# A change to a kernel

A Trainium2 kernel in raw Bass. Each change is traced through the code before it is run; then its result is given, and at the end why.

## The inputs

From the reference program:

~~~python
kernel_name = 'mk_metaformer_d2_conv_nhwc256_r4_9fd320'
~~~

The reference program's inputs, by name, type and shape:

~~~text
x: float32 [32, 16, 16, 64]
L0_conv_w_qkv: float32 [64, 768]
L0_conv_pos_emb: float32 [15, 15]
L0_conv_w_out: float32 [256, 64]
L0_conv_b_out: float32 [64]
L0_ffn_gate_w: float32 [64, 16]
L0_ffn_gate_b: float32 [16]
L0_ffn_w1: float32 [16, 64, 128]
L0_ffn_w2: float32 [16, 64, 128]
L0_ffn_w3: float32 [16, 128, 64]
L1_conv_w1: float32 [64]
L1_conv_b1: float32 [1]
L1_conv_w2: float32 [64]
L1_conv_b2: float32 [1]
L1_conv_w3: float32 [64]
L1_conv_b3: float32 [1]
L1_ffn_router_w: float32 [8, 64]
L1_ffn_w1: float32 [8, 682, 64]
L1_ffn_w2: float32 [8, 64, 682]
L1_ffn_w3: float32 [8, 682, 64]
~~~

## The kernel

This version passes the check below. Parts that the changes do not touch are left out, as marked.

~~~python
from contextlib import ExitStack
import concourse.bass as bass
from concourse import mybir
F32 = mybir.dt.float32
F32R = mybir.dt.float32r
U32 = mybir.dt.uint32
I32 = mybir.dt.int32
BF16 = mybir.dt.bfloat16
ALU = mybir.AluOpType
ACT = mybir.ActivationFunctionType
AX = mybir.AxisListType
P = 128
C = 64
IMAGES = 32
WIN = 64
HEADS, HEAD_DIM = 8, 32
INNER = HEADS * HEAD_DIM
TILES = IMAGES * 2
# ... lines 19 to 21 left out
SUBS = 2
KEPT = 4
ROWS = SUBS * P
# ... lines 25 to 33 left out
        self.sem, self.per = sems.take(name), per
    def count(self, n, k=None):
        value = n * self.per + (self.per if k is None else k)
        return max(value, 0) if isinstance(value, int) else value
def stand_alone(eng, spare):
    eng.sem_inc(spare.sem, 1)
def columns(x, n, width):
    return x[:, bass.ds(n * width, width)]
def attention_phase(nc, mem, ins, X, moe):
    with ExitStack() as route_ctx:
        bank = route_ctx.enter_context(nc.psum_tensor("xt_ps", [P, 512], F32))
        route = routing(nc, route_ctx, mem, ins, X, moe, bank)
        attend(nc, mem, ins, X, moe, route, bank)
def attend(nc, mem, ins, X, moe, route, xt_ps):
    with ExitStack() as ctx:
        def sb(name, shape, dt=F32):
            return ctx.enter_context(nc.sbuf_tensor(name, shape, dt))
        def pb(name):
            return ctx.enter_context(nc.psum_tensor(name, [P, 512], F32))
        def sig(name, per=1):
            return Signal(mem["sems"], nc, "at_" + name, per)
        ident = mem["ident"]
        b_out = sb("b_out_sb", [P, 2 * C])
        wq_t = sb("wq_t_sb", [HEAD_DIM, HEADS * C])
        wk_t2 = sb("wk_t2_sb", [HEAD_DIM, HEADS * 2 * C])
        wv_blk = sb("wv_blk_sb", [P, 2 * INNER])
        w_out = sb("w_out_sb", [P, 2, C])
        rel_bias = sb("rel_bias_sb", [P, WIN])
        mask = sb("mask_sb", [P, 2, WIN])
        bias = sb("bias_sb", [P, 2, WIN])
        a_blk = sb("a_blk", [P, HEADS, P])
        stats = sb("stats", [P, 2, 6])
        mean_var = sb("mean_var", [P, 2, 2])
# ... lines 67 to 82 stand in the diff
        u_ps, v_ps = [pb("u_ps0"), pb("u_ps1")], pb("v_ps")
        s_ps = [pb("s_ps0"), pb("s_ps1")]
# ... lines 85 to 90 stand in the diff
        xn_done = sig("xn_done", 2)
# ... lines 92 to 100 stand in the diff
        biased = sig("biased", 2)
# ... lines 102 to 112 stand in the diff
        x_added = sig("x_added")
        LOADS = [(X, "x"), (b_out, "b_out2"), (wq_t, "wq_t"), (wk_t2, "wk_t2"), (wv_blk, "wv_blk"),
                 (w_out, "w_out"), (rel_bias, "rel_bias"), (mask, "mask"), (ident, "ident")]
        with nc.Block() as block:
# ... lines 117 to 121 left out
            @block.gpsimd
            def _(pool):
# ... lines 124 to 131 stand in the diff
                for u in range(2):
                    nc.vector.tensor_tensor(bias[:, u], rel_bias[:], mask[:, u], ALU.add)
        with nc.Block() as block:
            @block.tensor
            def _(pe):
                for g in range(2):
                    for h in range(4):
                        head = 4 * g + h
                        last = nc.tensor.matmul(u_ps[g][:, h * C:(h + 1) * C],
                                                wk_t2[:, head * 2 * C:(head + 1) * 2 * C],
                                                wq_t[:, head * C:(head + 1) * C], start=True, stop=True)
                    last.then_inc(a_made.sem, 1)
            @block.vector
            def _(dve):
                for g in range(2):
                    dve.wait_ge(a_made.sem, g + 1)
                    for v in range(2):
                        rows = slice(v * C, (v + 1) * C)
                        nc.vector.tensor_copy(a_blk[rows, 4 * g:4 * g + 4, rows],
                                              u_ps[g][rows, 0:4 * C].rearrange("p (h c) -> p h c", h=4))
        def dve_stats(dve, n, i):
            dve.wait_ge(rstd_done.sem, rstd_done.count(n - 1))
            x = columns(X, n, 2 * C)
# ... lines 155 to 161 left out
        def pool_rstd(pool, n, i):
            pool.wait_ge(stats_done.sem, stats_done.count(n))
            nc.gpsimd.tensor_tensor(var_eps[:], mean_var[:, :, 1], mem["eps6"][:, 0:2], ALU.add
                                    ).then_inc(rstd_done.sem, 1)
            pool.wait_ge(xn_done.sem, xn_done.count(n - 1))
            nc.gpsimd.tensor_tensor(minus_mean[:], mean_var[:, :, 0], mem["minus_one"][:, 0:2], ALU.mult
# ... lines 168 to 172 left out
            nc.gpsimd.tensor_tensor(shift[:], minus_mean[:], rstd[:], ALU.mult).then_inc(rstd_done.sem, 1)
        def act_norm(act, n, i):
            act.wait_ge(rstd_done.sem, rstd_done.count(n))
            act.wait_ge(xt_done.sem, xt_done.count(n - 2))
            x = columns(X, n, 2 * C)
# ... lines 178 to 180 left out
        def pool_bias(pool, n):
            pool.wait_ge(xn_done.sem, xn_done.count(n))
            stand_alone(pool, spare)
            x = columns(X, n, 2 * C)
            nc.gpsimd.tensor_tensor(x, x, b_out[:], ALU.add).then_inc(x_biased.sem, 1)
        def pool_shift(pool, n, u):
            pool.wait_ge(max_done.sem, max_done.count(n, u + 1))
            nc.gpsimd.tensor_tensor(t_sb[u][:], t_sb[u][:],
                                    row_max[:, u, :].unsqueeze(2).to_broadcast([P, HEADS, WIN]),
                                    ALU.subtract).then_inc(shifted.sem, 1)
        def pe_front(pe, n, i, part):
            if part == 0:
                pe.wait_ge(xn_done.sem, xn_done.count(n))
# ... lines 194 to 214 stand in the diff
        def pe_back(pe, n, i, part):
            if part in (0, 1):
                u = part
                pe.wait_ge(exp_done.sem, exp_done.count(n, u + 1))
                pe.wait_ge(ot_kept.sem, ot_kept.count(n - 1))
                pe.wait_ge(x_added.sem, x_added.count(n - 1))
                for g in range(4):
                    last = nc.tensor.transpose(pt_ps[u][:, g * P:(g + 1) * P],
                                               prob[i][u][:, g * P:(g + 1) * P], ident[:])
                last.then_inc(pt_done.sem, 1)
            if part in (2, 3):
                u = part - 2
                pe.wait_ge(pt_kept.sem, pt_kept.count(n, u + 1))
# ... lines 228 to 236 stand in the diff
                for u in range(2):
                    for half in range(2):
                        last = nc.tensor.transpose(pt_ps[0][:, (2 * u + half) * P:(2 * u + half + 1) * P],
                                                   on_sb[u][:, half * P:(half + 1) * P], ident[:])
                last.then_inc(ot_done.sem, 1)
            if part == 5:
                pe.wait_ge(ot_kept.sem, ot_kept.count(n))
                for v in range(2):
                    for half in range(2):
                        last = nc.tensor.matmul(pt_ps[1][:, v * C:(v + 1) * C],
# ... lines 247 to 257 stand in the diff
            nc.scalar.activation(u_sb[:, 4 * g:4 * g + 4].rearrange("p h t -> p (h t)"), u_ps[g][:],
                                 ACT.Copy).then_inc(u_kept.sem, 1)
# ... lines 260 to 266 stand in the diff
            act.wait_ge(pt_done.sem, pt_done.count(n, u + 1))
            act.wait_ge(o_done.sem, o_done.count(n - 1))
            nc.scalar.activation(pt_sb[u][:], pt_ps[u][:], ACT.Copy).then_inc(pt_kept.sem, 1)
        def act_keep_ot(act, n):
            act.wait_ge(ot_done.sem, ot_done.count(n))
            act.wait_ge(y_done.sem, y_done.count(n - 1))
            nc.scalar.activation(ot_sb[:].rearrange("p hv u t -> p u hv t"),
# ... lines 274 to 298 stand in the diff
            nc.vector.scalar_tensor_tensor(out=t_sb[u][:], in0=s_ps[u][:].rearrange("p (h t) -> p h t", h=HEADS),
                                           scalar=SCALE, in1=bias[:, u].unsqueeze(1).to_broadcast([P, HEADS, WIN]),
                                           op0=ALU.mult, op1=ALU.add).then_inc(biased.sem, 1)
# ... lines 302 to 325 stand in the diff
            x = columns(X, n, 2 * C)
            nc.vector.tensor_tensor(x, pt_ps[1][:, 0:2 * C], x, ALU.add).then_inc(x_added.sem, 1)
        def has(m):
            return not isinstance(m, int) or 0 <= m < IMAGES
# ... lines 330 to 339 left out
        def pe_step(pe, k, j):
# ... lines 341 to 348 left out
            if has(m - 1):
# ... lines 350 to 355 stand in the diff
                    pe_back(pe, m - 1, 1 - i, part)
# ... lines 357 to 369 left out
        def act_step(act, k, j):
            m, i, unit = units(k, j)
# ... lines 372 to 382 stand in the diff
                act_norm(act, m + 1, 1 - i)
# ... lines 384 to 392 left out
            if at := unit(6):
                moe.w_up.act_hi(act, *at)
        def dve_step(dve, k, j):
# ... lines 396 to 398 left out
            if has(m + 1):
                dve_stats(dve, m + 1, 1 - i)
# ... lines 401 to 408 stand in the diff
                route.dve_choose(dve, at[0], at[1])
# ... lines 410 to 425 stand in the diff
                route.dve_room(dve, at[1], at[2])
# ... lines 427 to 509 left out
class Front:
    def __init__(self, nc, ctx, mem, X, prefix, eps, bank=None):
        def sb(name, shape, dt=F32):
            return ctx.enter_context(nc.sbuf_tensor(prefix + name, shape, dt))
        def sig(name, per):
            return Signal(mem["sems"], nc, prefix + name, per)
        self.nc, self.mem, self.X, self.eps = nc, mem, X, mem[eps]
# ... lines 517 to 522 left out
        self.xt_ps = bank or ctx.enter_context(nc.psum_tensor(prefix + "xt_ps", [P, UNIT * P], F32))
# ... lines 524 to 527 left out
        self.xt_done = sig("xt_done", 1)
# ... lines 529 to 544 left out
        nc, mem = self.nc, self.mem
# ... lines 546 to 565 left out
    def pe_transpose(self, pe, n, i):
        pe.wait_ge(self.xn_done.sem, self.xn_done.count(n))
        pe.wait_ge(self.stack_done.sem, self.stack_done.count(n - 1))
        for t in range(UNIT):
            last = self.nc.tensor.transpose(self.xt_ps[:, t * P:(t + 1) * P],
                                            self.xn[i][:, t].rearrange("p a c -> p (a c)"), self.mem["ident"][:])
        last.then_inc(self.xt_done.sem, 1)
    def act_hi(self, act, n, i):
        act.wait_ge(self.xt_done.sem, self.xt_done.count(n))
        act.wait_ge(self.stack_free.sem, self.stack_free.count(n - 2))
        self.nc.scalar.activation(self.stack[i][:], self.xt_ps[:], ACT.Copy).then_inc(self.hi_done.sem, 1)
    def dve_lo(self, dve, n, i):
        dve.wait_ge(self.hi_done.sem, self.hi_done.count(n))
        self.nc.vector.tensor_tensor(self.stack[i][C:P], self.xt_ps[C:P], self.stack[i][C:P].bitcast(F32),
                                     ALU.subtract).then_inc(self.stack_done.sem, 1)
class Split:
    def __init__(self, ctx, nc, sems, name, cols, pieces=1):
        self.nc, self.name, self.width = nc, name, cols // pieces
        self.hi, self.lo = (ctx.enter_context(nc.sbuf_tensor(f"{name}_{x}", [P, cols], F32R)) for x in ("hi", "lo"))
# ... lines 585 to 592 left out
    def act_hi(self, act, n=0, i=0, q=0):
        act.wait_ge(self.loaded[i].sem, self.loaded[i].count(q))
        self.nc.scalar.activation(columns(self.hi, n, self.width), self.raw[i][:], ACT.Copy
                                  ).then_inc(self.hi_done.sem, 1)
    def dve_lo(self, dve, n=0, i=0):
        dve.wait_ge(self.hi_done.sem, self.hi_done.count(n))
        self.nc.vector.tensor_tensor(columns(self.lo, n, self.width), self.raw[i][:],
                                     columns(self.hi, n, self.width).bitcast(F32), ALU.subtract
                                     ).then_inc(self.lo_done.sem, 1)
class Stacked:
    def __init__(self, ctx, nc, sems, name, cols, pieces):
        self.nc, self.name, self.width = nc, name, cols // pieces
        self.both = ctx.enter_context(nc.sbuf_tensor(f"{name}_both", [P, cols], F32R))
# ... lines 606 to 612 left out
    def act_hi(self, act, n=0, i=0, q=0):
        act.wait_ge(self.loaded[i].sem, self.loaded[i].count(q))
        self.nc.scalar.activation(columns(self.both, n, self.width), self.raw[i][:], ACT.Copy
                                  ).then_inc(self.hi_done.sem, 1)
    def dve_lo(self, dve, n=0, i=0):
        dve.wait_ge(self.hi_done.sem, self.hi_done.count(n))
        lower = columns(self.both, n, self.width)[C:P]
        self.nc.vector.tensor_tensor(lower, self.raw[i][C:P], lower.bitcast(F32), ALU.subtract
                                     ).then_inc(self.lo_done.sem, 1)
class Moe:
    def __init__(self, ctx, nc, sems, lasting, prefix, experts, chunks, hidden, guard):
        def sb(name, shape, dt=F32):
            return ctx.enter_context(nc.sbuf_tensor(prefix + name, shape, dt))
        self.nc, self.prefix, self.guard = nc, prefix, guard
        self.E, self.chunks, self.hidden = experts, chunks, hidden
# ... lines 628 to 631 left out
        self.sent = nc.dram_tensor(prefix + "sent", ((experts * self.REGION + experts) * ROWS, 2 * C + 2), F32).ap()
        self.done = nc.dram_tensor(prefix + "done", (self.FILL + 2 * experts * ROWS, C), F32).ap()
# ... lines 634 to 664 left out
def routing(nc, ctx, mem, ins, X, moe, bank=None):
    prefix, E = moe.prefix, moe.E
    def sb(name, shape, dt=F32):
        return ctx.enter_context(nc.sbuf_tensor(prefix + name, shape, dt))
    def sig(name, per=1):
        return Signal(mem["sems"], nc, prefix + name, per)
# ... lines 671 to 681 left out
    both = [sb(f"both{i}", [P, UNIT + 1, E], BF16) for i in range(2)]
# ... lines 683 to 685 left out
    rows = [sb(f"rows{i}", [P, UNIT, 2, 2 * C + 2]) for i in range(2)]
    before, ones = sb("before", [P, P], BF16), sb("ones", [P, P], BF16)
# ... lines 688 to 710 left out
    def pe_logits(pe, n, i):
        pe.wait_ge(front.stack_done.sem, front.stack_done.count(n))
        pe.wait_ge(logit_kept.sem, logit_kept.count(n - 1))
        for t in range(UNIT):
            tokens = front.stack[i][:, t * P:(t + 1) * P]
            nc.tensor.matmul(router_ps[:, t * E:(t + 1) * E], tokens, moe.router.lo[:], start=True, stop=False)
            last = nc.tensor.matmul(router_ps[:, t * E:(t + 1) * E], tokens, moe.router.hi[:],
# ... lines 718 to 753 left out
    def pe_rank(pe, n, i):
# ... lines 755 to 763 left out
        for t in range(UNIT):
            last = nc.tensor.matmul(rank_ps[:, t * E:(t + 1) * E], ones[:], both[i][:, UNIT],
# ... lines 766 to 829 left out
    def pool_send(pool, n, i, tiles=range(UNIT)):
# ... lines 831 to 835 left out
        for t in tiles:
            for k in range(2):
                nc.gpsimd.indirect_dma_start(
                    out=moe.sent, out_offset=bass.IndirectOffsetOnAxis(ap=slot[i][:, k, t:t + 1], axis=0),
                    in_=rows[i][:, t, k], in_offset=None).then_inc(sent[i].sem, 16)
    def prepare():
        ready = sig("empty_ready").sem
        target = moe.fill[:, :, 2 * C].bitcast(U32)
        with nc.Block() as block:
            @block.sync
            def _(sp):
                for tile, src in LOADS:
                    sp.dma_start(tile[:], src).then_inc(loaded, 16)
# ... lines 849 to 871 left out
    count, fill_f, fill_row = sb("count", [P, E]), sb("fill_f", [P, E]), sb("fill_row", [P, E], I32)
# ... lines 873 to 881 left out
    def pe_finish(pe):
# ... lines 883 to 887 left out
        for k in range(2):
            last = nc.tensor.matmul(rank_ps[:, (k + 1) * P:(k + 2) * P], entry[:, k:k + 1].to_broadcast([P, P]),
                                    mem["ident"][:], start=True, stop=True)
        last.then_inc(spread.sem, 1)
    def dve_finish(dve):
        nc.vector.memset(one[:], 1.0).then_inc(shared.sem, 1)
        nc.vector.tensor_scalar(position[:], done_row[:, 0:1], 1.0 / TILES, None, ALU.mult).then_inc(shared.sem, 1)
# ... lines 895 to 897 left out
        nc.vector.tensor_tensor(fill_f[:], count[:], moe.region_row[:], ALU.add).then_inc(raised.sem, 1)
        nc.vector.tensor_scalar(whole[:], count[:], float(ROWS - 1), None, ALU.add).then_inc(raised.sem, 1)
# ... lines 900 to 914 left out
        nc.vector.tensor_tensor(jump[:], behind[:], skip[:], ALU.mult).then_inc(jump_done.sem, 1)
        nc.vector.tensor_reduce(entry[:, 1:2], behind[:, 0:E - 1], axis=AX.X, op=ALU.add).then_inc(entered.sem, 1)
        dve.wait_ge(jump_done.sem, jump_done.count(0))
        nc.vector.tensor_reduce(jumped[:], jump[:], axis=AX.X, op=ALU.add).then_inc(jump_sum.sem, 1)
        dve.wait_ge(jump_sum.sem, jump_sum.count(0))
        nc.vector.tensor_tensor(entry[:, 0:1], jumped[:], position[:], ALU.add).then_inc(entered.sem, 1)
# ... lines 921 to 923 left out
    def fill(eng, experts):
        eng.wait_ge(fill_at.sem, fill_at.count(0))
        for e in experts:
            at = eng.value_load(fill_row[0:1, e:e + 1], min_val=0, max_val=E * moe.REGION * ROWS - ROWS)
            eng.dma_start(moe.sent[bass.ds(at, ROWS), :].rearrange("(p s) c -> p s c", s=SUBS),
# ... lines 929 to 953 left out
def experts_phase(nc, mem, X, moe, out=None, stored=None):
    prefix, E, chunks, hidden, HALF, LIST = moe.prefix, moe.E, moe.chunks, moe.hidden, moe.HALF, moe.LIST
    GROUPS = -(-chunks // 2)
    SIDE = chunks // GROUPS
    WIDE = SIDE * ROWS
    with ExitStack() as ctx:
        def sb(name, shape, dt=F32):
            return ctx.enter_context(nc.sbuf_tensor(prefix + name, shape, dt))
        def ps(name):
            return ctx.enter_context(nc.psum_tensor(prefix + name, [P, 512], F32))
        def sig(name, per=1):
            return Signal(mem["sems"], nc, prefix + name, per)
# ... lines 966 to 972 stand in the diff
        h1_ps, h2_ps = [ps("h1_ps0"), ps("h1_ps1")], [ps("h2_ps0"), ps("h2_ps1")]
        y_ps = [ps("y_ps0"), ps("y_ps1")]
        spare = sig("x_spare", 0)
        x_loaded = [sig(f"x_loaded{i}", 16) for i in range(PASS)]
        w_loaded = [sig(f"w_loaded{i}", 16) for i in range(KEPT)]
        xt_done = sig("x_t_done")
        hi_kept, lo_kept = sig("hi_kept"), sig("lo_kept")
        h1_done, h2_done = sig("h1_done", GROUPS), sig("h2_done", GROUPS)
# ... lines 981 to 988 left out
        def load_x(sp, n, q, i):
# ... lines 990 to 992 left out
            rows = moe.sent[bass.ds(tile * ROWS, ROWS), :].rearrange("(p s) c -> p s c", s=SUBS)
            sp.dma_start(x_in[i][:], rows).then_inc(x_loaded[i].sem, 16)
        def load_w(sp, n, i):
            if not isinstance(n, int) or n >= KEPT:
                sp.wait_ge(h2_done.sem, h2_done.count(n - KEPT))
            e = sp.value_load(moe.expert_at(n), min_val=0, max_val=E - 1)
            sp.dma_start(w_now[i % KEPT][:].bitcast(F32),
                         moe.w_up.both[:, bass.ds(e * (2 * HALF), 2 * HALF)].bitcast(F32)
                         ).then_inc(w_loaded[i % KEPT].sem, 16)
        def pool_send(pool, n, q, i):
            pool.wait_ge(y_kept.sem, y_kept.count(n))
            stand_alone(pool, spare)
            for s in range(SUBS):
                nc.gpsimd.indirect_dma_start(
                    out=moe.done,
                    out_offset=bass.IndirectOffsetOnAxis(ap=x_in[i][:, s, 2 * C:2 * C + 1].bitcast(U32), axis=0),
# ... lines 1009 to 1017 stand in the diff
        def pe_up(pe, n, q, i, g):
            if g == 0:
                pe.wait_ge(lo_kept.sem, lo_kept.count(n))
                pe.wait_ge(w_loaded[i % KEPT].sem, w_loaded[i % KEPT].count((PASS // KEPT) * q + i // KEPT))
            pe.wait_ge(h_kept.sem, before(h_kept, n, g, 2))
            b = (n * GROUPS + g) % 2 if isinstance(n, int) else (i * GROUPS + g) % 2
            for m, (bank, done) in enumerate(((h1_ps, h1_done), (h2_ps, h2_done))):
                for c in range(SIDE):
# ... lines 1026 to 1032 stand in the diff
            pe.wait_ge(h_kept.sem, h_kept.count(n, g + 1))
            if g == 0:
                pe.wait_ge(y_kept.sem, y_kept.count(n - 2))
            k = (i * GROUPS + g) % 4
            for c in range(SIDE):
                chunk = g * SIDE + c
                for s in range(SUBS):
                    last = nc.tensor.matmul(
                        y_ps[i % 2][:, s * C:(s + 1) * C], ht[k][:, c * ROWS + s * P:c * ROWS + (s + 1) * P],
                        moe.w_down[:, bass.ds(e * (chunks * C) + chunk * C, C)],
                        start=chunk == 0 and s == 0, stop=chunk == chunks - 1, skip_group_check=True)
# ... lines 1044 to 1054 stand in the diff
            act.wait_ge(h_kept.sem, before(h_kept, n, g, 2))
            b = (i * GROUPS + g) % 2
            nc.scalar.activation(silu[b][:], h1_ps[b][0:hidden, 0:WIDE], ACT.Silu).then_inc(silu_done.sem, 1)
        def dve_hidden(dve, n, i, g):
            dve.wait_ge(h2_done.sem, h2_done.count(n, g + 1))
# ... lines 1060 to 1062 left out
            nc.vector.tensor_tensor(ht[k][:], h2_ps[b][0:hidden, 0:WIDE], silu[b][:], ALU.mult
                                    ).then_inc(h_kept.sem, 1)
        def dve_keep_y(dve, n, i):
            dve.wait_ge(down_done.sem, down_done.count(n))
            nc.vector.tensor_tensor(y_sb[i][:], y_ps[i % 2][:, 0:SUBS * C].rearrange("p (s c) -> p s c", s=SUBS),
                                    x_in[i][:, :, 2 * C + 1:].to_broadcast([P, SUBS, C]), ALU.mult
                                    ).then_inc(y_kept.sem, 1)
        def at_step(q, i, by):
            q, i = q + (i + by) // PASS, (i + by) % PASS
# ... lines 1072 to 1078 stand in the diff
        def pe_step(pe, q, i, experts):
            def down(back, g):
                if at := at_step(q, i, back):
                    if i + back not in experts:
                        experts[i + back] = expert_of_tile(at[0])
                    pe_down(pe, at[0], at[2], g, experts[i + back])
# ... lines 1085 to 1091 stand in the diff
        def act_step(act, q, i):
# ... lines 1093 to 1105 stand in the diff
                    dve_keep_y(dve, at[0], at[2])
        def pool_step(pool, q, i):
            if at := at_step(q, i, -1):
                pool_send(pool, *at)
        PASSES = LIST // PASS
        with nc.Block() as block:
            @block.sync
            def _(sp):
                sp.wait_ge(moe.listed.sem, moe.listed.count(0))
# ... lines 1115 to 1121 stand in the diff
                for i in range(PASS):
                    sp_step(sp, 0, i)
                with nc.sync.Fori(1, PASSES - 1) as q:
                    for i in range(PASS):
                        sp_step(sp, q, i)
                for i in range(PASS):
# ... lines 1128 to 1134 stand in the diff
                with nc.tensor.Fori(1, PASSES - 1) as q:
                    experts = {}
                    for i in range(PASS):
                        pe_step(pe, q, i, experts)
                experts = {}
                for i in range(PASS + 2):
# ... lines 1141 to 1147 stand in the diff
                    for i in range(PASS):
                        act_step(act, q, i)
                for i in range(PASS):
# ... lines 1151 to 1157 stand in the diff
                    for i in range(PASS):
# ... lines 1159 to 1173 left out
    WIDTH = TILES * C // PARTS
    ctx = mem["last"]
    with ExitStack() as room:
# ... lines 1177 to 1179 left out
        with nc.Block() as block:
            @block.sync
            def _(sp):
                for part in range(PARTS):
                    for k in range(2):
                        rows = moe.done[k * P * TILES:(k + 1) * P * TILES, :].rearrange("(p t) c -> p (t c)", t=TILES)
                        cols = slice(part * WIDTH, (part + 1) * WIDTH)
                        sp.dma_start(back[:, k, cols], rows[:, cols]).then_inc(back_in[part], 16)
                if out is not None:
                    for part in range(PARTS):
                        sp.wait_ge(added, 2 * part + 2)
                        cols = slice(part * WIDTH, (part + 1) * WIDTH)
                        sp.dma_start(out[:, cols], X[:, cols]).then_inc(stored, 16)
# ... lines 1193 to 1199 left out
            def _(dve):
                for part in range(PARTS):
                    cols = slice(part * WIDTH, (part + 1) * WIDTH)
                    dve.wait_ge(back_in[part], 32)
                    nc.vector.tensor_tensor(X[:, cols], X[:, cols], back[:, 0, cols], ALU.add).then_inc(added, 1)
                    dve.wait_ge(added, 2 * part + 1)
                    nc.vector.tensor_tensor(X[:, cols], X[:, cols], back[:, 1, cols], ALU.add).then_inc(added, 1)
# ... lines 1207 to 1210 left out
def mix(nc, mem, ins, X, moe, route):
    with ExitStack() as ctx:
        def sb(name, shape, dt=F32):
            return ctx.enter_context(nc.sbuf_tensor("mx_" + name, shape, dt))
        def pb(name):
            return ctx.enter_context(nc.psum_tensor("mx_" + name, [P, 512], F32))
        def sig(name, per=1):
            return Signal(mem["sems"], nc, "mx_" + name, per)
# ... lines 1219 to 1260 left out
        def pe_up(pe, n, i):
# ... lines 1262 to 1265 left out
            for k, bank in enumerate((x0_ps, x2_ps)):
                cols = slice(k * P, (k + 1) * P)
# ... lines 1268 to 1270 left out
            for t in range(UNIT):
                tokens = front.stack[i][:, t * P:(t + 1) * P]
                nc.tensor.matmul(x1_ps[:, 2 * t:2 * t + 2], tokens, w.lo[:, 2 * P:], start=True, stop=False)
                last = nc.tensor.matmul(x1_ps[:, 2 * t:2 * t + 2], tokens, w.hi[:, 2 * P:], start=False, stop=True)
            last.then_inc(up_done.sem, 1)
# ... lines 1276 to 1284 left out
        def dve_bound(dve, n, i):
            dve.wait_ge(up_done.sem, up_done.count(n, 3))
            dve.wait_ge(weighted.sem, weighted.count(n - 1))
            nc.vector.tensor_scalar(x1[:].rearrange("p m v -> p (m v)"),
                                    x1_ps[:, 0:2 * UNIT].rearrange("p (t two) -> p t two", two=2)[:, :, 0],
                                    b[:, 1:2], None, ALU.add).then_inc(x1_kept.sem, 1)
# ... lines 1291 to 1310 left out
        def dve_sum(dve, n, i, t):
            dve.wait_ge(weighted.sem, weighted.count(n, t + 1))
            if t == 0:
                dve.wait_ge(x2_kept.sem, x2_kept.count(n))
            dve.wait_ge(summed.sem, summed.count(n, t - 1))
            nc.vector.tensor_tensor_reduce(out=product[t % 2][:], in0=weight[t % 2][:], in1=x2[i][:, t // 2], scale=1.0,
                                           scalar=0.0, op0=ALU.mult, op1=ALU.add, accum_out=num[:, t:t + 1]
                                           ).then_inc(summed.sem, 1)
# ... lines 1319 to 1336 left out
        def has(n):
            return not isinstance(n, int) or 0 <= n < UNITS
# ... lines 1339 to 1476 left out
        X = ctx.enter_context(nc.sbuf_tensor("X", [P, TILES * C], F32))
        mem = {"ident": ctx.enter_context(nc.sbuf_tensor("ident_sb", [P, P], F32))}
# ... lines 1479 to 1497 left out
    return np.ascontiguousarray(np.roll(y, (4, 4), axis=(1, 2)))
def lay_out(v, np):
# ... lines 1500 to 1525 left out
    cols = [np.tile(v[f"L1_conv_w{k}"][:, None], (2, w)) for k, w in ((1, P), (3, P), (2, 2))]
# ... lines 1527 to 1559 left out
~~~

## The check

Each version is built for the chip and then run in the instruction-level simulator with its race detector on. The run must end, and the outputs must be finite and agree with the reference within bounds. A version can fail by a data race, a semaphore race, a deadlock, NaN or inf, wrong values, a read of memory that it has not written, or a refusal by the build. The simulator fills memory that was never written with NaN and refuses most reads of bytes that still belong to an earlier tile.

## Change 1, to the kernel above

~~~diff
--- before.py
+++ after.py
@@ -67,16 +67,14 @@
         var_eps, minus_mean = sb("var_eps", [P, 2]), sb("minus_mean", [P, 2])
         rstd, shift = sb("rstd", [P, 2]), sb("shift", [P, 2])
         xn = [sb(f"xn{i}", [P, 2 * C]) for i in range(2)]
-        xt = [sb(f"xt{i}", [P, P]) for i in range(2)]
-        xt_twice = [sb(f"xt_twice{i}", [P, 2, 2, WIN]) for i in range(2)]
+        x_apart = [sb(f"x_apart{i}", [P, 2, 5 * WIN]) for i in range(2)]
         xq_blk = [sb(f"xq_blk{i}", [P, 2, P]) for i in range(2)]
         u_sb = sb("u_sb", [P, HEADS, P])
-        v_blk = [[sb(f"v_blk{i}{u}", [P, 2, 4, C]) for u in range(2)] for i in range(2)]
+        v_blk = [[sb(f"v_blk{i}{u}", [P, 2, 4, C + 2]) for u in range(2)] for i in range(2)]
         t_sb = [sb(f"t_sb{u}", [P, HEADS, WIN]) for u in range(2)]
         row_max = sb("row_max", [P, 2, HEADS])
         prob = [[sb(f"prob{i}{u}", [P, HEADS * WIN]) for u in range(2)] for i in range(2)]
-        row_sum = [[sb(f"row_sum{i}{u}", [P, HEADS]) for u in range(2)] for i in range(2)]
-        inv_sum = [[sb(f"inv_sum{i}{u}", [P, HEADS]) for u in range(2)] for i in range(2)]
+        inv_sum = [sb(f"inv_sum{u}", [P, HEADS]) for u in range(2)]
         pt_sb = [sb(f"pt_sb{u}", [P, 512]) for u in range(2)]
         on_sb = [sb(f"on_sb{u}", [P, INNER]) for u in range(2)]
         ot_sb = sb("ot_sb", [P, 4, 2, WIN])
@@ -85,6 +83,7 @@
         pt_ps = [pb("pt_ps0"), pb("pt_ps1")]
         spare = sig("spare", 0)
         loaded = sig("loaded", 0)
+        cleared = sig("cleared", 0)
         a_made = sig("a_made", 0)
         stats_done = sig("stats_done", 4)
         rstd_done = sig("rstd_done", 4)
@@ -92,9 +91,9 @@
         x_biased = sig("x_biased")
         xt_done = sig("xt_done")
         xt_kept = sig("xt_kept")
-        xt_spread = sig("xt_spread", 4)
+        xt_spread = sig("xt_spread", 2)
         v_done = sig("v_done", 2)
-        v_kept = sig("v_kept", 4)
+        v_kept = sig("v_kept", 2)
         u_done = sig("u_done", 2)
         u_kept = sig("u_kept", 2)
         s_done = sig("s_done", 2)
@@ -102,11 +101,11 @@
         max_done = sig("max_done", 2)
         shifted = sig("shifted", 2)
         exp_done = sig("exp_done", 2)
-        sum_done = sig("sum_done", 4)
+        sum_done = sig("sum_done", 2)
         pt_done = sig("pt_done", 2)
         pt_kept = sig("pt_kept", 2)
         o_done = sig("o_done", 2)
-        on_done = sig("on_done", 4)
+        on_done = sig("on_done", 2)
         ot_done = sig("ot_done")
         ot_kept = sig("ot_kept")
         y_done = sig("y_done")
@@ -124,8 +123,12 @@
                 for tile, value in [(mem["minus_half"], -0.5), (mem["minus_one"], -1.0), (mem["eps6"], 1e-6),
                                     (mem["eps5"], 1e-5)]:
                     nc.gpsimd.memset(tile[:], value)
-                for tile in [a_blk] + xq_blk + v_blk[0] + v_blk[1]:
-                    nc.gpsimd.memset(tile[:], 0.0)
+                for tile in [a_blk] + xq_blk + x_apart + v_blk[0] + v_blk[1]:
+                    nc.gpsimd.memset(tile[:], 0.0).then_inc(cleared.sem, 1)
+                pool.wait_ge(cleared.sem, 9)
+                for tile in v_blk[0] + v_blk[1]:
+                    for e in range(2):
+                        nc.gpsimd.memset(tile[e * WIN:(e + 1) * WIN, :, :, C + e:C + e + 1], 1.0)
             @block.vector
             def _(dve):
                 dve.wait_ge(loaded.sem, 16 * len(LOADS))
@@ -194,21 +197,28 @@
                 nc.tensor.transpose(xt_ps[:, 0:P], xn[i][:], ident[:]).then_inc(xt_done.sem, 1)
             if part in (3, 4):
                 u = part - 3
-                pe.wait_ge(xt_spread.sem, xt_spread.count(n))
-                pe.wait_ge(v_kept.sem, v_kept.count(n - 1 + u, 4 - 2 * u))
-                nc.tensor.matmul(v_ps[:], xt_twice[i][:, u].rearrange("p a t -> p (a t)"),
-                                 wv_blk[:], start=True, stop=True).then_inc(v_done.sem, 1)
+                pe.wait_ge(xt_kept.sem, xt_kept.count(n))
+                pe.wait_ge(v_kept.sem, v_kept.count(n - 1 + u, 2 - u))
+                for e in range(2):
+                    own = slice(e * HEAD_DIM, (e + 1) * HEAD_DIM)
+                    last = nc.tensor.matmul(
+                        v_ps[:].rearrange("p (vg ed) -> p vg ed", ed=C)[:, :, own],
+                        x_apart[i][:].rearrange("p e x -> p (e x)")[:, e * 4 * WIN + u * P:e * 4 * WIN + (u + 1) * P],
+                        wv_blk[:].rearrange("p (vg ed) -> p vg ed", ed=C)[:, :, own], start=True, stop=True)
+                last.then_inc(v_done.sem, 1)
             if part in (1, 2):
                 g = part - 1
                 pe.wait_ge(xt_kept.sem, xt_kept.count(n))
                 pe.wait_ge(u_kept.sem, u_kept.count(n - 1, g + 1))
                 for h in range(4):
-                    last = nc.tensor.matmul(u_ps[g][:, h * P:(h + 1) * P], a_blk[:, 4 * g + h], xt[i][:],
+                    last = nc.tensor.matmul(u_ps[g][:, h * P:(h + 1) * P].rearrange("p (u t) -> p u t", u=2),
+                                            a_blk[:, 4 * g + h], x_alone(i),
                                             start=True, stop=True)
                 last.then_inc(u_done.sem, 1)
             if part in (5, 6):
                 u = part - 5
                 pe.wait_ge(u_kept.sem, u_kept.count(n))
+                pe.wait_ge(xt_spread.sem, xt_spread.count(n))
                 pe.wait_ge(on_done.sem, on_done.count(n - 1))
                 nc.tensor.matmul(s_ps[u][:], xq_blk[i][:, u], u_sb[:, :, u * WIN:(u + 1) * WIN],
                                  start=True, stop=True).then_inc(s_done.sem, 1)
@@ -228,9 +238,11 @@
                 pe.wait_ge(v_kept.sem, v_kept.count(n))
                 pe.wait_ge(biased.sem, biased.count(n, u + 1))
                 for g in range(4):
-                    last = nc.tensor.matmul(
-                        s_ps[u][:].rearrange("p (v g d) -> p v g d", v=2, g=4)[:, :, g],
-                        pt_sb[u][:, g * P:(g + 1) * P], v_blk[i][u][:, :, g], start=True, stop=True)
+                    for v in range(2):
+                        last = nc.tensor.matmul(
+                            s_ps[u][v * WIN:(v + 1) * WIN, g * (C + 2):(g + 1) * (C + 2)],
+                            pt_sb[u][:, g * P + v * WIN:g * P + (v + 1) * WIN], v_blk[i][u][:, v, g],
+                            start=True, stop=True)
                 last.then_inc(o_done.sem, 1)
             if part == 4:
                 pe.wait_ge(on_done.sem, on_done.count(n))
@@ -247,11 +259,20 @@
                                                 ot_sb[:, 2 * half + v].rearrange("p u t -> p (u t)"),
                                                 w_out[:, half], start=half == 0, stop=half == 1)
                 last.then_inc(y_done.sem, 1)
+        def x_alone(i):
+            return x_apart[i][:, 0, 0:2 * P].rearrange("p (u t) -> p u t", t=P)[:, :, 0:WIN]
         def act_keep_xt(act, n, i):
             act.wait_ge(xt_done.sem, xt_done.count(n))
             act.wait_ge(u_done.sem, u_done.count(n - 2))
-            act.wait_ge(xt_spread.sem, xt_spread.count(n - 2))
-            nc.scalar.activation(xt[i][:], xt_ps[:, 0:P], ACT.Copy).then_inc(xt_kept.sem, 1)
+            act.wait_ge(v_done.sem, v_done.count(n - 2))
+            own = x_apart[i][:, :, 0:2 * P].rearrange("p e (u t) -> p e u t", t=P)[:, :, :, 0:WIN]
+            nc.scalar.activation(own, xt_ps[:, 0:P].rearrange("p (u t) -> p u t", u=2).unsqueeze(1)
+                                 .to_broadcast([P, 2, 2, WIN]), ACT.Copy).then_inc(xt_kept.sem, 1)
+        def act_keep_v(act, n, i, u):
+            act.wait_ge(v_done.sem, v_done.count(n, u + 1))
+            act.wait_ge(o_done.sem, o_done.count(n - 2))
+            nc.scalar.activation(v_blk[i][u][:].rearrange("p v g x -> p (v g) x")[:, :, 0:C],
+                                 v_ps[:].rearrange("p (vg ed) -> p vg ed", ed=C), ACT.Copy).then_inc(v_kept.sem, 1)
         def act_keep_u(act, n, g):
             act.wait_ge(u_done.sem, u_done.count(n, g + 1))
             act.wait_ge(s_done.sem, s_done.count(n - 1))
@@ -260,7 +281,6 @@
         def act_exp(act, n, i, u):
             act.wait_ge(shifted.sem, shifted.count(n, u + 1))
             act.wait_ge(pt_done.sem, pt_done.count(n - 2))
-            act.wait_ge(sum_done.sem, sum_done.count(n - 2))
             nc.scalar.activation(prob[i][u][:], t_sb[u][:].rearrange("p h t -> p (h t)"),
                                  ACT.Exp).then_inc(exp_done.sem, 1)
         def act_keep_pt(act, n, u):
@@ -274,25 +294,12 @@
                                  pt_ps[0][:].rearrange("p (u hv t) -> p u hv t", u=2, hv=4),
                                  ACT.Copy).then_inc(ot_kept.sem, 1)
         def dve_spread_xt(dve, n, i):
-            dve.wait_ge(xt_kept.sem, xt_kept.count(n))
+            dve.wait_ge(xt_done.sem, xt_done.count(n))
             dve.wait_ge(s_done.sem, s_done.count(n - 2))
-            dve.wait_ge(v_done.sem, v_done.count(n - 2))
-            src = xt[i][:].rearrange("p (u t) -> p u t", u=2)
-            for a in range(2):
-                nc.vector.tensor_copy(xt_twice[i][:, :, a], src).then_inc(xt_spread.sem, 1)
             for v in range(2):
                 rows = slice(v * C, (v + 1) * C)
-                nc.vector.tensor_copy(xq_blk[i][rows, :, v * WIN:(v + 1) * WIN], src[rows]
-                                      ).then_inc(xt_spread.sem, 1)
-        def dve_keep_v(dve, n, i, u):
-            dve.wait_ge(v_done.sem, v_done.count(n, u + 1))
-            dve.wait_ge(o_done.sem, o_done.count(n - 2))
-            for half in range(2):
-                rows = slice(half * WIN, (half + 1) * WIN)
-                cols = slice(half * HEAD_DIM, (half + 1) * HEAD_DIM)
-                src = v_ps[rows].rearrange("p (vg e) -> p vg e", e=2 * HEAD_DIM)
-                nc.vector.tensor_copy(v_blk[i][u][rows].rearrange("p v g e -> p (v g) e")[:, :, cols],
-                                      src[:, :, cols]).then_inc(v_kept.sem, 1)
+                nc.vector.tensor_copy(xq_blk[i][rows, :, v * WIN:(v + 1) * WIN],
+                                      xt_ps[rows, 0:P].rearrange("p (u t) -> p u t", u=2)).then_inc(xt_spread.sem, 1)
         def dve_bias_max(dve, n, u):
             dve.wait_ge(s_done.sem, s_done.count(n, u + 1))
             dve.wait_ge(exp_done.sem, exp_done.count(n - 1))
@@ -302,24 +309,18 @@
             dve.wait_ge(biased.sem, biased.count(n, u + 1))
             dve.wait_ge(shifted.sem, shifted.count(n - 1))
             nc.vector.tensor_reduce(row_max[:, u], t_sb[u][:], axis=AX.X, op=ALU.max).then_inc(max_done.sem, 1)
-        def dve_sum(dve, n, i, u):
-            dve.wait_ge(exp_done.sem, exp_done.count(n, u + 1))
-            dve.wait_ge(on_done.sem, on_done.count(n - 2))
-            nc.vector.tensor_reduce(row_sum[i][u][:], prob[i][u][:].rearrange("p (h t) -> p h t", h=HEADS),
-                                    axis=AX.X, op=ALU.add).then_inc(sum_done.sem, 1)
-            dve.wait_ge(sum_done.sem, sum_done.count(n, 2 * u + 1))
-            nc.vector.reciprocal(inv_sum[i][u][:], row_sum[i][u][:]).then_inc(sum_done.sem, 1)
-        def dve_normalise(dve, n, i, u):
+        def dve_normalise(dve, n, u):
             dve.wait_ge(o_done.sem, o_done.count(n, u + 1))
-            dve.wait_ge(sum_done.sem, sum_done.count(n, 2 * u + 2))
             dve.wait_ge(ot_done.sem, ot_done.count(n - 1))
-            for v in range(2):
-                rows = slice(v * WIN, (v + 1) * WIN)
-                nc.vector.tensor_tensor(
-                    on_sb[u][rows].rearrange("p (h d) -> p h d", h=HEADS),
-                    s_ps[u][rows, v * INNER:(v + 1) * INNER].rearrange("p (h d) -> p h d", h=HEADS),
-                    inv_sum[i][u][rows].unsqueeze(2).to_broadcast([WIN, HEADS, HEAD_DIM]),
-                    ALU.mult).then_inc(on_done.sem, 1)
+            o = s_ps[u][:, 0:4 * (C + 2)].rearrange("p (g x) -> p g x", g=4)
+            nc.vector.reciprocal(inv_sum[u][:].rearrange("p (g e) -> p g e", g=4), o[:, :, C:C + 2]
+                                 ).then_inc(sum_done.sem, 1)
+            dve.wait_ge(sum_done.sem, sum_done.count(n, u + 1))
+            nc.vector.tensor_tensor(
+                on_sb[u][:].rearrange("p (g e d) -> p g e d", g=4, e=2),
+                o[:, :, 0:C].rearrange("p g (e d) -> p g e d", e=2),
+                inv_sum[u][:].rearrange("p (g e) -> p g e", g=4).unsqueeze(3).to_broadcast([P, 4, 2, HEAD_DIM]),
+                ALU.mult).then_inc(on_done.sem, 1)
         def dve_residual(dve, n):
             dve.wait_ge(y_done.sem, y_done.count(n))
             dve.wait_ge(x_biased.sem, x_biased.count(n))
@@ -350,6 +351,8 @@
                 for part in range(2):
                     pe_back(pe, m - 1, 1 - i, part)
             if at := unit(4):
+                if has(m):
+                    pe.wait_ge(xt_spread.sem, xt_spread.count(m))
                 route.front.pe_transpose(pe, at[0], at[1])
             if has(m - 1):
                 for part in range(2, 4):
@@ -372,11 +375,14 @@
             if has(m):
                 act_keep_u(act, m, 0)
                 act_keep_u(act, m, 1)
+                act_keep_v(act, m, i, 0)
             if has(m - 1):
                 act_keep_pt(act, m - 1, 0)
                 act_keep_pt(act, m - 1, 1)
             if at := unit(4):
                 route.front.act_hi(act, at[0], at[1])
+            if has(m):
+                act_keep_v(act, m, i, 1)
             if has(m - 1):
                 act_keep_ot(act, m - 1)
             if has(m + 1):
@@ -401,8 +407,6 @@
                 dve_mean_var(dve, m + 1)
             if at := unit(5):
                 route.dve_top(dve, at[0])
-            if has(m):
-                dve_keep_v(dve, m, i, 0)
             if at := unit(7):
                 moe.w_up.dve_lo(dve, at[0], at[1])
             if at := unit(5):
@@ -410,16 +414,11 @@
             if at := unit(6):
                 route.dve_rows(dve, at[0], at[1])
                 route.dve_gate(dve, at[0], at[1])
-            if has(m - 1):
-                dve_sum(dve, m - 1, 1 - i, 0)
-                dve_sum(dve, m - 1, 1 - i, 1)
             if at := unit(4):
                 route.front.dve_lo(dve, at[0], at[1])
             if has(m - 1):
-                dve_normalise(dve, m - 1, 1 - i, 0)
-                dve_normalise(dve, m - 1, 1 - i, 1)
-            if has(m):
-                dve_keep_v(dve, m, i, 1)
+                dve_normalise(dve, m - 1, 0)
+                dve_normalise(dve, m - 1, 1)
             if at := unit(4):
                 route.dve_logits(dve, at[0])
             if at := unit(5):
@@ -966,7 +965,7 @@
         x_in = [sb(f"x_in{i}", [P, SUBS, 2 * C + 2]) for i in range(PASS)]
         y_sb = [sb(f"y_sb{i}", [P, SUBS, C]) for i in range(PASS)]
         w_now = [sb(f"w_now{i}", [P, 2 * HALF], F32R) for i in range(KEPT)]
-        x_hi, x_lo = ([sb(f"x_{x}{i}", [P, ROWS], F32R) for i in range(2)] for x in ("hi", "lo"))
+        x_hi, x_lo = ([sb(f"x_{x}{i}", [P, ROWS], F32R) for i in range(4)] for x in ("hi", "lo"))
         silu = [sb(f"silu{i}", [hidden, WIDE]) for i in range(2)]
         ht = [sb(f"ht{i}", [hidden, WIDE]) for i in range(4)]
         xt_ps = ps("x_t_ps")
@@ -1009,9 +1008,9 @@
                     in_=y_sb[i][:, s], in_offset=None).then_inc(y_sent[i].sem, 16)
         def pe_transpose(pe, n, q, i):
             pe.wait_ge(x_loaded[i].sem, x_loaded[i].count(q))
-            pe.wait_ge(lo_kept.sem, lo_kept.count(n - 1))
+            pe.wait_ge(lo_kept.sem, lo_kept.count(n - 2))
             for s in range(SUBS):
-                last = nc.tensor.transpose(xt_ps[:, s * P:(s + 1) * P], x_in[i][:, s, 0:2 * C], mem["ident"][:])
+                last = nc.tensor.transpose(xt_ps[:, (i % 2) * ROWS + s * P:(i % 2) * ROWS + (s + 1) * P], x_in[i][:, s, 0:2 * C], mem["ident"][:])
             last.then_inc(xt_done.sem, 1)
         def expert_of_tile(n):
             return nc.tensor.value_load(moe.expert_at(n), min_val=0, max_val=E - 1)
@@ -1026,7 +1025,7 @@
                     at = m * HALF + (g * SIDE + c) * hidden
                     for x in (x_lo, x_hi):
                         last = nc.tensor.matmul(bank[b][0:hidden, c * ROWS:(c + 1) * ROWS],
-                                                w_now[i % KEPT][:, at:at + hidden], x[i % 2][:],
+                                                w_now[i % KEPT][:, at:at + hidden], x[i % 4][:],
                                                 start=x is x_lo, stop=x is x_hi)
                 last.then_inc(done.sem, 1)
         def pe_down(pe, n, i, g, e):
@@ -1044,11 +1043,11 @@
             last.then_inc(down_done.sem, 1)
         def act_hi(act, n, i):
             act.wait_ge(xt_done.sem, xt_done.count(n))
-            act.wait_ge(h2_done.sem, h2_done.count(n - 2))
-            nc.scalar.activation(x_hi[i % 2][:], xt_ps[:, 0:ROWS], ACT.Copy).then_inc(hi_kept.sem, 1)
+            act.wait_ge(h2_done.sem, h2_done.count(n - 4))
+            nc.scalar.activation(x_hi[i % 4][:], columns(xt_ps, i % 2, ROWS), ACT.Copy).then_inc(hi_kept.sem, 1)
         def dve_lo(dve, n, i):
             dve.wait_ge(hi_kept.sem, hi_kept.count(n))
-            nc.vector.tensor_tensor(x_lo[i % 2][:], xt_ps[:, 0:ROWS], x_hi[i % 2][:].bitcast(F32), ALU.subtract
+            nc.vector.tensor_tensor(x_lo[i % 4][:], columns(xt_ps, i % 2, ROWS), x_hi[i % 4][:].bitcast(F32), ALU.subtract
                                     ).then_inc(lo_kept.sem, 1)
         def act_silu(act, n, i, g):
             act.wait_ge(h1_done.sem, h1_done.count(n, g + 1))
@@ -1072,7 +1071,7 @@
             n = PASS * q + i
             return None if isinstance(n, int) and not 0 <= n < LIST else (n, q, i)
         def sp_step(sp, q, i):
-            if at := at_step(q, i, 3):
+            if at := at_step(q, i, 4):
                 load_x(sp, *at)
             if at := at_step(q, i, 2):
                 load_w(sp, at[0], at[2])
@@ -1085,7 +1084,7 @@
             for g in range(GROUPS):
                 if at := at_step(q, i, 0):
                     pe_up(pe, *at, g)
-                if g == 0 and (at := at_step(q, i, 1)):
+                if g == 0 and (at := at_step(q, i, 2)):
                     pe_transpose(pe, *at)
                 back, which = divmod(g - 2, GROUPS)
                 down(back, which)
@@ -1093,13 +1092,13 @@
             for g in range(GROUPS):
                 if at := at_step(q, i, 0):
                     act_silu(act, at[0], at[2], g)
-                if g == 0 and (at := at_step(q, i, 1)):
+                if g == 0 and (at := at_step(q, i, 2)):
                     act_hi(act, at[0], at[2])
         def dve_step(dve, q, i):
             for g in range(GROUPS):
                 if at := at_step(q, i, 0):
                     dve_hidden(dve, at[0], at[2], g)
-                if g == 0 and (at := at_step(q, i, 1)):
+                if g == 0 and (at := at_step(q, i, 2)):
                     dve_lo(dve, at[0], at[2])
                 back, which = divmod(g - 3, GROUPS)
                 if which == GROUPS - 1 and (at := at_step(q, i, back)):
@@ -1115,7 +1114,7 @@
                 sp.wait_ge(moe.filled.sem, moe.filled.count(0))
                 for i in range(2):
                     sp.wait_ge(moe.sent_all[i].sem, moe.sent_all[i].count(UNITS // 2 - 1))
-                for i in range(3):
+                for i in range(4):
                     load_x(sp, i, 0, i)
                     if i < 2:
                         load_w(sp, i, i)
@@ -1128,7 +1127,8 @@
                     sp_step(sp, PASSES - 1, i)
             @block.tensor
             def _(pe):
-                pe_transpose(pe, 0, 0, 0)
+                for n in range(2):
+                    pe_transpose(pe, n, 0, n)
                 experts = {}
                 for i in range(PASS):
                     pe_step(pe, 0, i, experts)
@@ -1141,7 +1141,8 @@
                     pe_step(pe, PASSES - 1, i, experts)
             @block.scalar
             def _(act):
-                act_hi(act, 0, 0)
+                for n in range(2):
+                    act_hi(act, n, n)
                 for i in range(PASS):
                     act_step(act, 0, i)
                 with nc.scalar.Fori(1, PASSES - 1) as q:
@@ -1151,7 +1152,8 @@
                     act_step(act, PASSES - 1, i)
             @block.vector
             def _(dve):
-                dve_lo(dve, 0, 0)
+                for n in range(2):
+                    dve_lo(dve, n, n)
                 for i in range(PASS):
                     dve_step(dve, 0, i)
                 with nc.vector.Fori(1, PASSES - 1) as q:
~~~

### Trace

1. The hunks, in order.
- Buffers: `xt` and `xt_twice` give way to `x_apart` [P,2,320]; `v_blk` widens to 66 columns; `row_sum` goes; `inv_sum` is per `u`.
- Semaphores: new `cleared`; `xt_spread`, `v_kept`, `sum_done`, `on_done` drop to 2 per image.
- Pool set-up: counted zero memsets, then ones in columns 64 and 65 of `v_blk`.
- `pe_front`: two strided matmuls into `v_ps`; the `u_ps` matmuls read `x_alone(i)`; the `xt_spread` wait moves to parts 5 and 6.
- `pe_back`: eight matmuls of 66 columns into halves of `s_ps[u]`.
- `act_keep_xt` writes `x_apart` from `xt_ps`; new `act_keep_v`; `act_exp` loses a wait.
- `dve_spread_xt` reads `xt_ps` and waits on `xt_done`; `dve_keep_v` and `dve_sum` go; `dve_normalise` takes sums from PSUM.
- Step functions: a new PE wait before `route.front.pe_transpose`; calls moved.
- Experts: four `x_hi`/`x_lo` slots, two halves of `x_t_ps`, look-ahead 2 for transposes and 4 for loads, longer prologues.

2. Set-up. The memset list holds 1 + 2 + 2 + 2 + 2 = 9 tiles, which matches `pool.wait_ge(cleared.sem, 9)`. The ones are written after all zeros have landed. They go to partitions 0-63 at column 64 and partitions 64-127 at column 65; `act_keep_v` writes only `[:, :, 0:C]`, so they survive.

3. Layout of `x_apart`. `act_keep_xt` writes, for e and u in 0..1, flat columns 320e + 128u + (0..63): 0-63, 128-191, 320-383, 448-511. The matmul takes flat columns 256e + 128u + (0..127). For e=0, u=0 that is 0-127: data, then zeros. For e=1, u=0 it is 256-383: zeros, then data. For e=1, u=1 it is 384-511: zeros, then data. Output partitions 0-63 thus carry e=0 and 64-127 carry e=1, and the off-blocks of `v_ps` are written as zeros. The two matmuls cover all 512 columns. The second `start=True` clears the bank's bits; the Trainium skill, "PSUM — Partial Sum Buffer", states that this leaves the data in place, and nothing accumulates here. `x_alone` reads columns 0-63 and 128-191, both written.

4. Readers of attention's `xt_ps`. The writer is `nc.tensor.transpose(xt_ps[:, 0:P], xn[i][:], ident[:]).then_inc(xt_done.sem, 1)`. Before the change ScalarE alone read this transpose's output, and VectorE read the SBUF copy after `xt_kept`. Now it has two readers:
- ScalarE, `act_keep_xt`: waits on `xt_done.count(n)`, `u_done.count(n - 2)`, `v_done.count(n - 2)`, then reads `xt_ps[:, 0:P]` on all 128 partitions.
- VectorE, `dve_spread_xt`: waits on `xt_done.count(n)`, `s_done.count(n - 2)`, then reads `xt_ps[rows, 0:P]` for rows 0-63 and 64-127.

Does anything order the two? For n=0 both wait for `xt_done` ≥ 1 and the other counts clamp to 0. For n=15 both wait for 16, plus PE counts of 28 from image 13. For n=31 both wait for 32 and 60. All of these are PE increments, none made after either read of image n. The line `dve.wait_ge(xt_kept.sem, ...)` was replaced, and `act.wait_ge(xt_spread.sem, ...)` was removed. The call positions lie partly in lines left out, but no printed wait ties one read of image n to the other. The same skill page states that two different engines on one bank and quadrant at once raise a collision, a ScalarE read against a VectorE read included. Both reads are released by one increment, on the same bank and all four quadrants, for every image.

5. Overwrite of that bank. `route.front.pe_transpose` now waits `xt_spread.count(m)` first, which closes VectorE's read of image m against it. The next attention transpose, part 0 of image n+1, shows only an `xn_done` wait; PE has by then passed `xt_spread.count(n)` in part 5 and `xt_kept.count(n)` in part 1, provided the parts run in that order, which lines 341 to 348 and 357 to 369 decide and which are left out.

6. Experts, `x_t_ps`. It is one [P,512] fp32 tensor, a single 2 KiB bank; ROWS = 256, so the halves are columns 0-255 and 256-511. PE prologue: `pe_transpose(0)` waits `lo_kept.count(-2)` = 0, and `pe_transpose(1)` waits `lo_kept.count(-1)` = 0. `act_hi(0)` waits `xt_done` ≥ 1 and reads columns 0-255; `dve_lo(0)` follows `hi_kept` ≥ 1 and reads them too. PE meanwhile writes columns 256-511 for tile 1, held only by `x_loaded[1]`. In the steady state, transpose n waits `lo_kept` ≥ n−1, that is `dve_lo(n-2)`; `pe_up(n-2)` asks for the same count. Nothing holds transpose n behind `act_hi(n-1)` or `dve_lo(n-1)`, which read the other half, when `GROUPS` is 1. Likewise `act_hi(1)` needs only `xt_done` ≥ 2 and can overlap `dve_lo(0)`. The bytes are disjoint, but the skill page says disjoint columns of one bank and quadrant still collide. This is a second unordered bank sharing, with a PE write as one party.

7. `v_ps` and `v_blk`. With per 2, part 3 (u=0) waits `v_kept.count(n-1, 2)` = 2n, and part 4 waits `count(n, 1)` = 2n+1: each follows the previous copy out. `act_keep_v` waits `v_done.count(n, u+1)` and `o_done.count(n-2)`, covering the last reader of slot i. `pe_back` waits `v_kept.count(n)` before reading. Is there a cycle? `act_keep_v(m, 1)` stands after `act_keep_pt(m-1)` and `front.act_hi`, and needs PE part 4 of m, which needs `act_keep_v(m, 0)`, issued earlier. `pe_back(m-1)` parts 2 and 3 need `v_kept.count(m-1)`, met in the prior step. No cycle appears in the printed order.

8. `s_ps[u]` outputs. Columns run to 4 × 66 = 264, partitions start at 0 or 64, lhsT is [128,64], rhs [128,66], with offsets on 8-byte boundaries. Both v write all 264 columns, so `o` is fully written. Column 64+e sums the probabilities of partition half e, which is positive, so the reciprocal is finite. Each VectorE instruction takes one PSUM tensor input.

9. Removed waits. `act_exp` no longer needs `sum_done`, since PE is the only reader left of `prob` and `pt_done.count(n - 2)` stays. `inv_sum[u]` is rewritten by the reciprocal of image n after `ot_done.count(n - 1)`, which PE raises only after `on_done.count(n-1)`, so the earlier multiply has completed. `sum_done.count(n, u+1)` orders the reciprocal before its multiply.

10. Expert slots. `act_hi(n)` waits `h2_done.count(n - 4)`, the last reader of slot n % 4; `dve_lo` inherits it through `hi_kept`. Indexing by `i % 4` needs PASS to be a multiple of 4, and look-ahead 4 depends on the waits in `load_x`; both are left out.

11. Weighing. Counts, shapes and layouts close in steps 2, 3, 7, 8 and 9, and no operand appears illegal. Two bank sharings stay open. First in program order is step 4: ScalarE and VectorE read `xt_ps` on the same `xt_done` increment from image 0. Step 6 comes later and is structural from the prologue on: PE writes one half of `x_t_ps` with no order against reads of the other. The version would pass only if the detector judged by bytes and ignored read pairs. The forecast is a PSUM bank conflict.

Verdict before the run: it fails with a data race (chance of passing: 17 in 100).

### Result

The version failed with a data race.

~~~text
PsumBankConflict: PSUM bank conflict (core 0): DVE READ(xt_ps) and the earlier Activation READ(xt_ps) both use PSUM bank 0, partitions 0-31, and nothing orders them: the earlier instruction is Activation instruction #4 and engine DVE is only synchronized with Activation instructions through #3.
Prior Instruction I-1914 : ACT Activation wait:S[at_v_done]>=0 out=[dt.float32@x_apart0_set:[[640, 128], [320, 2], [128, 2], [1, 64]]] in=[dt.float32@xt_ps_set:[[512, 128], [0, 2], [1, 128]], 0, 1, 0] func=ActivationFunctionType.Copy  update:S[at_xt_kept]++1
Current Instruction I-2922 : DVE TensorCopy wait:S[at_s_done]>=0 out=[dt.float32@xq_blk0_set:[[256, 64], [128, 2], [1, 64]]] in=[dt.float32@xt_ps_set:[[512, 64], [1, 128]]]  update:S[at_xt_spread]++1
~~~

## Trying a fix

Step 4 found this fault: I-1914 is `act_keep_xt` (ACT #4), I-2922 `dve_spread_xt`, both reading `xt_ps`, bank 0; DVE is synchronised only through ACT #3. An `xt_kept` wait must order the reads. Step 6's shared `x_t_ps` bank needs two banks, which keep the look-ahead.

~~~diff
--- before.py
+++ after.py
@@ -295,5 +295,5 @@
                                  ACT.Copy).then_inc(ot_kept.sem, 1)
         def dve_spread_xt(dve, n, i):
-            dve.wait_ge(xt_done.sem, xt_done.count(n))
+            dve.wait_ge(xt_kept.sem, xt_kept.count(n))
             dve.wait_ge(s_done.sem, s_done.count(n - 2))
             for v in range(2):
@@ -969,5 +969,5 @@
         silu = [sb(f"silu{i}", [hidden, WIDE]) for i in range(2)]
         ht = [sb(f"ht{i}", [hidden, WIDE]) for i in range(4)]
-        xt_ps = ps("x_t_ps")
+        xt_ps = [ps("x_t_ps0"), ps("x_t_ps1")]
         h1_ps, h2_ps = [ps("h1_ps0"), ps("h1_ps1")], [ps("h2_ps0"), ps("h2_ps1")]
         y_ps = [ps("y_ps0"), ps("y_ps1")]
@@ -1011,5 +1011,5 @@
             pe.wait_ge(lo_kept.sem, lo_kept.count(n - 2))
             for s in range(SUBS):
-                last = nc.tensor.transpose(xt_ps[:, (i % 2) * ROWS + s * P:(i % 2) * ROWS + (s + 1) * P], x_in[i][:, s, 0:2 * C], mem["ident"][:])
+                last = nc.tensor.transpose(xt_ps[i % 2][:, s * P:(s + 1) * P], x_in[i][:, s, 0:2 * C], mem["ident"][:])
             last.then_inc(xt_done.sem, 1)
         def expert_of_tile(n):
@@ -1045,8 +1045,8 @@
             act.wait_ge(xt_done.sem, xt_done.count(n))
             act.wait_ge(h2_done.sem, h2_done.count(n - 4))
-            nc.scalar.activation(x_hi[i % 4][:], columns(xt_ps, i % 2, ROWS), ACT.Copy).then_inc(hi_kept.sem, 1)
+            nc.scalar.activation(x_hi[i % 4][:], xt_ps[i % 2][:, 0:ROWS], ACT.Copy).then_inc(hi_kept.sem, 1)
         def dve_lo(dve, n, i):
             dve.wait_ge(hi_kept.sem, hi_kept.count(n))
-            nc.vector.tensor_tensor(x_lo[i % 4][:], columns(xt_ps, i % 2, ROWS), x_hi[i % 4][:].bitcast(F32), ALU.subtract
+            nc.vector.tensor_tensor(x_lo[i % 4][:], xt_ps[i % 2][:, 0:ROWS], x_hi[i % 4][:].bitcast(F32), ALU.subtract
                                     ).then_inc(lo_kept.sem, 1)
         def act_silu(act, n, i, g):
~~~

The `xt_kept` increment follows ScalarE's read and, through it, `xt_done`, so both orders hold. In the expert phase `lo_kept.count(n - 2)` closes both reads of the reused bank. The printed PSUM tensors there rise from seven to eight, exactly the space. Remaining risks are a left-out PSUM allocation, other writers of the attention bank in left-out route lines, and the `load_x` waits; a pass is more likely than not. Chance of passing: 77 in 100.

The patched version passed the check.

The run confirms the forecast: the eight expert banks fit, and no fault shows in the simulator (the patched version was not run on a chip). The `xt_kept` wait cures the reported pair; it gives up the overlap of the two reads of `xt_ps`, while VectorE still reads PSUM. The split of `x_t_ps` keeps the look-ahead, but no run tested that hunk alone, so its need rests on the bank rule and the overlap in the prologue, not on a run.

## Why change 1 failed

The rule is in the message and in the Trainium skill, "PSUM — Partial Sum Buffer": two engines may not use one bank and quadrant at once, reads against reads included. If the reads overlap, the chip raises `PSUM_COLLISION` and colliding readers mostly get wrong data (not run on a chip). Before the change VectorE read the SBUF copy `xt[i]`, and each expert transpose waited on `lo_kept.count(n - 1)`.

The trace in hindsight. Step 4 decided it and holds.

Steps 5, 7 and 10 rested partly on left-out lines. In step 6 the prologue overlap follows from printed code, but the steady-state "Nothing holds transpose n" also depends on `GROUPS` and `before`, whose values are not printed.

The message settles part of step 11's doubt: the detector counts read pairs and reports by bank and partitions. These two reads also share bytes, and the patched version had already split `x_t_ps`, so neither run tests disjoint columns of one bank. The patched version keeps the four slots and the load look-ahead of 4, which settles step 10 in the simulator only.

To carry over. When a change makes a second engine access a PSUM bank and quadrant that another engine uses, check that something orders the two accesses, such as a wait by one engine on the other's completion semaphore; a shared wait on the producer does not order two readers. Disjoint columns of one bank and quadrant need the same ordering or separate banks.
